# A change to a kernel

A Trainium2 kernel in Tile for eight cores. Each change is traced through the code before it is run; then its result is given, and at the end why.

## The inputs

From the reference program:

~~~python
kernel_name = 'mk_prb_d1_jaxref_r8_17d8d5'
_drawn_inputs = setup_float32
def setup_float32(seed: int=0):
    np.random.seed(seed)
    _w = jnp.asarray
    def _L0_attn_setup():
        import jax, jax.numpy as jnp
        import numpy as np
        D_MODEL = 128
        NUM_HEADS = 16
        D_HEAD = 64
        N_CTX = 256
        BATCH = 4
        NEG_INF = -10000000000.0
        key = jax.random.key(0)
        k1, k2, k3, k4, k5 = jax.random.split(key, 5)
        s = 1.0 / np.sqrt(D_MODEL).astype(np.float32)
        x = jax.random.normal(k1, (BATCH, N_CTX, D_MODEL), dtype=jnp.float32)
        W_K = jax.random.normal(k2, (NUM_HEADS, D_HEAD, D_MODEL), dtype=jnp.float32) * s
        W_Q = jax.random.normal(k3, (NUM_HEADS, D_HEAD, D_MODEL), dtype=jnp.float32) * s
        W_V = jax.random.normal(k4, (NUM_HEADS, D_HEAD, D_MODEL), dtype=jnp.float32) * s
        W_O = jax.random.normal(k5, (D_MODEL, NUM_HEADS * D_HEAD), dtype=jnp.float32) * s
        return {'x': x, 'W_K': W_K, 'W_Q': W_Q, 'W_V': W_V, 'W_O': W_O}
    _L0_attn_in = _L0_attn_setup()
    def _L0_ffn_setup():
        import jax, jax.numpy as jnp
        import numpy as np
        NUM_EXPERTS_TOTAL = 9
        TOP_K = 2
        key = jax.random.key(0)
        k0, k1, k2, k3, k4 = jax.random.split(key, 5)
        B, S, H, I = (2, 256, 128, 352)
        E = NUM_EXPERTS_TOTAL
        x = jax.random.normal(k0, (B, S, H), dtype=jnp.float32)
        Wr = jax.random.normal(k1, (H, E), dtype=jnp.float32) * 0.02
        Wg = jax.random.normal(k2, (E, H, I), dtype=jnp.float32) * 0.02
        Wu = jax.random.normal(k3, (E, H, I), dtype=jnp.float32) * 0.02
        Wd = jax.random.normal(k4, (E, I, H), dtype=jnp.float32) * 0.02
        return {'x': x, 'Wr': Wr, 'Wg': Wg, 'Wu': Wu, 'Wd': Wd}
    _L0_ffn_in = _L0_ffn_setup()
    _d = {'L0_attn_x': _L0_attn_in['x'], 'L0_attn_W_K': _L0_attn_in['W_K'], 'L0_attn_W_Q': _L0_attn_in['W_Q'], 'L0_attn_W_V': _L0_attn_in['W_V'], 'L0_attn_W_O': _L0_attn_in['W_O'], 'L0_ffn_Wr': _L0_ffn_in['Wr'], 'L0_ffn_Wg': _L0_ffn_in['Wg'], 'L0_ffn_Wu': _L0_ffn_in['Wu'], 'L0_ffn_Wd': _L0_ffn_in['Wd']}
    _x0 = _d['L0_attn_x']
    _d['L0_attn_x'] = jax.random.normal(jax.random.fold_in(jax.random.key(0), 1), (2, 1024, 128), dtype=_x0.dtype)
    del _x0
    return _d
def setup_float32(seed=0):
    import zlib
    import numpy as np
    out = dict(_drawn_inputs(seed))
    spreads = {}
    factors = {'L0_ffn_Wr': 8.0, 'L0_ffn_Wg': 8.0, 'L0_ffn_Wu': 8.0, 'L0_ffn_Wd': 8.0}
    for name, (base, spread) in spreads.items():
        noise = np.random.default_rng([zlib.crc32(name.encode()), seed]).standard_normal(out[name].shape)
        drawn = base * np.exp(spread * noise) if base else spread * noise
        out[name] = jnp.asarray(drawn.astype(out[name].dtype))
    for name, factor in factors.items():
        out[name] = (out[name] * factor).astype(out[name].dtype)
    return out
def setup_inputs():
    return {k: jnp.asarray(v).astype(jnp.bfloat16) for k, v in setup_float32(0).items()}
~~~

## The kernel

This version passes the check below.

~~~python
from concourse import bass, mybir
from concourse.libnrt import (
    PhysicalAddress,
    get_dma_mask_from_physical,
    logical_to_physical_core_id,
)
F32 = mybir.dt.float32
BF = mybir.dt.bfloat16
I32 = mybir.dt.int32
U32 = mybir.dt.uint32
AF = mybir.ActivationFunctionType
ALU = mybir.AluOpType
AX = mybir.AxisListType
ET = mybir.EngineType
CORES = 8
GROUP = 4
NE = 9
INTER = 352
N_PRE = 2
LAG = 2
SCORE_BOUND4 = 236.0
def input_shard_spec():
    heads = ("core_b", "hbm")
    return {
        "L0_attn_x": ("core_a", None, None),
        "L0_attn_W_K": (heads, None, None),
        "L0_attn_W_Q": (heads, None, None),
        "L0_attn_W_V": (heads, None, None),
        "L0_attn_W_O": (None, heads),
    }
def _engines(src, dst, want, taken):
    free = get_dma_mask_from_physical(src, dst) & ~taken
    mine = [e for e in range(16) if free >> e & 1][:want]
    assert len(mine) == want
    return sum(1 << e for e in mine)
def _chip(arm):
    rank = arm.logical % CORES
    base = arm.logical - rank
    phys = [
        logical_to_physical_core_id((base + k) % 128, arm.node_id_4, trn_type="TRN2")
        for k in range(CORES)
    ]
    assert phys[rank] == arm.pa.phys
    return rank, phys
def kernel(tc, ins, outs):
    with tc.manual_schedule(engines={ET.PE, ET.Activation, ET.DVE, ET.Pool}):
        _body(tc, ins, outs)
def _body(tc, ins, outs):
    nc = tc.nc
    x, wk, wq, wv, wo = (ins["L0_attn_" + k] for k in ("x", "W_K", "W_Q", "W_V", "W_O"))
    wr, wg, wu, wd = (ins["L0_ffn_" + k] for k in ("Wr", "Wg", "Wu", "Wd"))
    out = outs[0]
    units = [("p", e, None) for e in range(NE)] + [
        ("q", e, e + 1 if e + 1 < NE else None) for e in range(0, NE, 2)
    ]
    cw_d = nc.dram_tensor("cw_d", [NE, 256], BF)
    with (
        tc.sbuf_pool(name="cst", bufs=1) as cst,
        tc.sbuf_pool(name="wrk", bufs=3) as wrk,
        tc.sbuf_pool(name="ptp", bufs=5) as ptp,
        tc.psum_pool(name="ps_s", bufs=2) as ps_s,
        tc.psum_pool(name="ps_z", bufs=2) as ps_z,
        tc.psum_pool(name="ps_m", bufs=2) as ps_m,
        tc.collective(
            replica_groups=[list(range(CORES))],
            shared_outs=[
                (recv := cst.tile([128, GROUP, 256], BF, name="recv"))[:],
                (gath := cst.tile([128, CORES, 256], BF, name="gath"))[:],
            ],
            sems=2,
        ) as cc,
    ):
        xs = cst.tile([128, 8, 128], BF, name="xs")
        xflat = x[0]
        wqs = cst.tile([128, 2, 128], BF, name="wqs")
        wks = cst.tile([128, 2, 128], BF, name="wks")
        wvs = cst.tile([128, 2, 128], BF, name="wvs")
        wos = cst.tile([128, 256], BF, name="wos")
        def load_x(eng, h):
            eng.dma_start(
                out=xs[:, 4 * h : 4 * h + 4, :],
                in_=xflat[512 * h : 512 * h + 512, :].rearrange("(p t) d -> p t d", p=128),
            )
        def load_w(eng, s, w):
            eng.dma_start(out=s[:], in_=w.rearrange("(i j) h d -> (j h) i d", j=2))
        load_x(nc.sync, 0)
        load_w(nc.scalar, wqs, wq)
        load_w(nc.sync, wks, wk)
        load_x(nc.scalar, 1)
        load_w(nc.sync, wvs, wv)
        nc.sync.dma_start(out=wos[:], in_=wo[:, :])
        pid = nc.sync.partition_id()
        xm = cst.tile([128, 2, 128], BF, name="xm")
        nc.sync.dma_start(
            out=xm[:],
            in_=xflat[bass.ds((pid % GROUP) * 256, 256), :].rearrange("(p t) d -> p t d", p=128),
        )
        wrs = cst.tile([128, NE], BF, name="wrs")
        nc.sync.dma_start(out=wrs[:], in_=wr[:, :])
        wgs = cst.tile([128, NE, INTER], BF, name="wgs")
        nc.sync.dma_start(out=wgs[:], in_=wg.rearrange("e d i -> d e i"))
        wus = cst.tile([128, NE, INTER], BF, name="wus")
        nc.sync.dma_start(out=wus[:], in_=wu.rearrange("e d i -> d e i"))
        wds = cst.tile([128, NE, 3, 128], BF, name="wds")
        nc.sync.dma_start(
            out=wds[:, :, 0:2, :], in_=wd[:, 0:256, :].rearrange("e (p c) h -> p e c h", c=2)
        )
        nc.sync.dma_start(
            out=wds[0:96, :, 2, :], in_=wd[:, 256:352, :].rearrange("e p h -> p e h")
        )
        nc.scalar.preload_act_table_set("natural_log_exp_and_others")
        wtile = cst.tile([128, 512], BF, name="wtile")
        nc.vector.memset(wtile[:], 0.0)
        cwp = cst.tile([128, 2, 128], BF, name="cwp")
        nc.vector.memset(cwp[:], 0.0)
        ident = cst.tile([128, 128], BF, name="ident")
        nc.gpsimd.memset(ident[:], 1.0)
        nc.gpsimd.affine_select(
            out=ident[:], in_=ident[:], pattern=[[1, 128]], compare_op=ALU.is_equal,
            fill=0.0, base=0, channel_multiplier=-1,
        )
        eps = cst.tile([128, 1], F32, name="eps")
        nc.gpsimd.memset(eps[:], 1e-5)
        ones_b = cst.tile([128, 128], BF, name="ones_b")
        nc.gpsimd.memset(ones_b[:], 1.0 / 128.0)
        ones_f = cst.tile([128, 1], F32, name="ones_f")
        nc.gpsimd.memset(ones_f[:], 1.0)
        vaug = cst.tile([128, 8, 4, 65], BF, name="vaug")
        nc.gpsimd.memset(vaug[:, :, :, 64:65], 1.0)
        iota9 = cst.tile([128, NE], F32, name="iota9")
        nc.gpsimd.iota(iota9[:], pattern=[[1, NE]], base=0, channel_multiplier=0,
                       allow_small_or_imprecise_dtypes=True)
        def warm(n, size=512):
            wp = ps_z.tile([128, 512], F32, name="z")
            for _ in range(n):
                nc.tensor.matmul(wp[:, 0:size], lhsT=wtile[:, 0:128], rhs=wtile[:, 0:size], start=True, stop=True)
        wqkT = cst.tile([128, 2, 2, 128], BF, name="wqkT")
        wvoT = cst.tile([128, 2, 2, 128], BF, name="wvoT")
        wvT, woT = wvoT[:, 0], wvoT[:, 1]
        xnT = cst.tile([128, 1024], BF, name="xnT")
        st = cst.tile([128, 10, 6], F32, name="st")
        mv = cst.tile([128, 10, 2], F32, name="mv")
        rstd = cst.tile([128, 10], F32, name="rstd")
        xn = cst.tile([128, 8, 128], BF, name="xn")
        QT = cst.tile([128, 2, 1024], BF, name="QT")
        KT = cst.tile([128, 2, 1024], BF, name="KT")
        def stats(src, k0, k1, base):
            for t in range(k0, k1):
                nc.vector.bn_stats(st[:, t, :], src[:, t - base, :])
        def aggr(k0, k1):
            for t in range(k0, k1):
                nc.vector.bn_aggr(mv[:, t, :], st[:, t, :])
        def inv_std(k0, k1):
            nc.scalar.activation(rstd[:, k0:k1], mv[:, k0:k1, 1], AF.Ln, bias=eps[:])
            nc.scalar.activation(rstd[:, k0:k1], rstd[:, k0:k1], AF.Exp, scale=-0.5)
        def normed(eng, dst, src, k):
            eng.tensor_scalar(
                out=dst, in0=src, scalar1=mv[:, k, 0:1], scalar2=rstd[:, k : k + 1],
                op0=ALU.subtract, op1=ALU.mult,
            )
        def project(h, i, qk, eng):
            cols = slice(512 * h, 512 * h + 512)
            pp = ps_m.tile([128, 512], F32, name="m")
            nc.tensor.matmul(pp[:], lhsT=wqkT[:, qk, i, :], rhs=xnT[:, cols], start=True, stop=True)
            dst = (QT, KT)[qk]
            copy(eng, dst[:, i, cols], pp[:])
        def copy(eng, dst, src):
            if eng is nc.scalar:
                eng.copy(dst, src)
            else:
                eng.tensor_copy(dst, src)
        def values(kb, eng):
            pp = ps_m.tile([128, 2, 256], F32, name="m")
            for u in range(2):
                nc.tensor.matmul(
                    pp[:, u, :], lhsT=xnT[:, 128 * (kb + u) : 128 * (kb + u) + 128],
                    rhs=wvT.rearrange("p a b -> p (a b)"), start=True, stop=True,
                )
            copy(eng, vaug[:, kb : kb + 2, :, 0:64], pp[:].rearrange("p u (h d) -> p u h d", d=64))
        warm(4)
        pw = ps_m.tile([128, 2, 2, 128], F32, name="m")
        for k, w in enumerate((wqs, wks)):
            for i in range(2):
                nc.tensor.matmul(pw[:, k, i, :], lhsT=w[:, i, :], rhs=ident[:], start=True, stop=True)
            if k == 0:
                warm(2, 128)
        mm = ps_s.tile([128, 2, 512], F32, name="s")
        for i in range(2):
            for j in range(2):
                r = slice(64 * j, 64 * j + 64)
                nc.tensor.matmul(mm[:, j, 128 * i : 128 * i + 128], lhsT=wqs[r, i, :], rhs=wks[r, i, :],
                                 start=True, stop=True)
        stats(xs, 0, 4, 0)
        aggr(0, 4)
        inv_std(0, 4)
        nc.scalar.copy(wqkT[:], pw[:])
        mb = cst.tile([128, 2, 256], BF, name="mb")
        nc.scalar.copy(mb[:], mm[:, :, 0:256])
        stats(xs, 4, 7, 0)
        warm(2)
        warm(1, 256)
        normed(nc.gpsimd, xn[:, 3, :], xs[:, 3, :], 3)
        for t in range(3):
            normed(nc.vector, xn[:, t, :], xs[:, t, :], t)
        stats(xs, 7, 8, 0)
        aggr(4, 8)
        pts = [ps_z.tile([128, 256], F32, name="z") for _ in range(2)]
        for t in range(4):
            for u in range(2):
                nc.tensor.matmul(pts[u][:].rearrange("d (p t) -> d t p", t=4)[:, t, :], lhsT=xn[:, t, :],
                                 rhs=ident[:, 64 * u : 64 * u + 64], start=True, stop=True)
        nc.scalar.copy(xnT[:, 0:256], pts[0][:])
        nc.vector.tensor_copy(xnT[:, 256:512], pts[1][:])
        inv_std(4, 8)
        for t in range(4, 8):
            normed(nc.gpsimd, xn[:, t, :], xs[:, t, :], t)
        stats(xm, 8, 10, 8)
        aggr(8, 10)
        project(0, 0, 0, nc.vector)
        project(0, 0, 1, nc.scalar)
        warm(2)
        zn = cst.tile([128, 8, 256], BF, name="zn")
        zT = cst.tile([128, 2, 1024], BF, name="zT")
        op = cst.tile([128, GROUP, 2, 128], BF, name="op")
        def project_a(c):
            pt = ps_m.tile([128, 2, 256], BF, name="m")
            for u in range(2):
                for i in range(2):
                    nc.tensor.transpose(pt[:, i, 128 * u : 128 * u + 128],
                                        zn[:, 2 * c + u, 128 * i : 128 * i + 128], ident[:])
            nc.vector.tensor_copy(zT[:, :, 256 * c : 256 * c + 256], pt[:])
        def project_b(c):
            po = ps_m.tile([128, 2, 128], F32, name="m")
            for t in range(2):
                for i in range(2):
                    nc.tensor.matmul(
                        po[:, t, :],
                        lhsT=zT[:, i, 256 * c : 256 * c + 256].rearrange("h (p t) -> h t p", t=2)[:, t, :],
                        rhs=woT[:, i, :], start=i == 0, stop=i == 1,
                    )
            nc.vector.tensor_copy(op[:, c, :, :], po[:])
        def scores(qg, hp, kb):
            q0 = max(512 * qg, 128 * kb)
            n = 512 * qg + 512 - q0
            sp = ps_s.tile([128, 2, 512], F32, name="s")
            for j in range(2):
                r = slice(64 * j, 64 * j + 64)
                nc.tensor.matmul(sp[:, j, 0:n], lhsT=KT[r, hp, 128 * kb : 128 * kb + 128],
                                 rhs=QT[r, hp, q0 : q0 + n], start=True, stop=True)
            pt = ptp.tile([128, 2, 512], BF, name="pt")
            nc.scalar.activation(pt[:, :, 0:n], sp[:, :, 0:n], AF.Exp, scale=0.125)
            if 128 * kb >= 512 * qg:
                nc.gpsimd.affine_select(
                    out=pt[:, :, 0:128], in_=pt[:, :, 0:128], pattern=[[0, 2], [1, 128]],
                    compare_op=ALU.is_ge, fill=0.0, base=0, channel_multiplier=-1,
                )
            return pt, q0
        zps = {}
        def weigh(qg, hp, kb, pt, q0):
            if kb == 0:
                zps[qg, hp] = [ps_z.tile([128, 2, 2, 65], F32, name="z") for _ in range(2)]
            zp = zps[qg, hp]
            for qt in range(q0 // 128, 4 * qg + 4):
                w = qt - 4 * qg
                for j in range(2):
                    nc.tensor.matmul(
                        zp[w // 2][:, w % 2, j, :],
                        lhsT=pt[:, j, 128 * qt - q0 : 128 * qt - q0 + 128],
                        rhs=vaug[:, kb, 2 * hp + j, :],
                        start=kb == 0 and w % 2 == 0 and j == 0,
                        stop=kb == qt and w % 2 == 1 and j == 1,
                        skip_group_check=True,
                    )
            if kb >= 4 * qg and kb % 2:
                v = kb % 4 // 2
                rs = wrk.tile([128, 2, 2, 1], F32, name="rs")
                nc.vector.reciprocal(rs[:], zp[v][:, :, :, 64:65])
                qt = 4 * qg + 2 * v
                nc.vector.tensor_tensor(
                    out=zn[:, qt : qt + 2, 128 * hp : 128 * hp + 128].rearrange("p a (j d) -> p a j d", d=64),
                    in0=zp[v][:, :, :, 0:64],
                    in1=rs[:].to_broadcast([128, 2, 2, 64]),
                    op=ALU.mult,
                )
        okf = cst.tile([1, 4], F32, name="okf")
        oki = cst.tile([1, 1], I32, name="oki")
        g4 = cst.tile([128, 4], F32, name="g4")
        junk = cst.tile([128, 128], BF, name="junk")
        def bound0():
            gg = ps_m.tile([128, 512], F32, name="m")
            for k in range(4):
                m_h = mb[:, k % 2, 128 * (k // 2) : 128 * (k // 2) + 128]
                nc.tensor.matmul(gg[:, 128 * k : 128 * k + 128], lhsT=m_h, rhs=m_h, start=True, stop=True)
            for k in range(4):
                nc.scalar.activation(junk[:], gg[:, 128 * k : 128 * k + 128], AF.Square, accum_out=g4[:, k : k + 1])
        def weights_vo():
            pv = ps_m.tile([128, 2, 2, 128], F32, name="m")
            for i in range(2):
                nc.tensor.matmul(pv[:, 0, i, :], lhsT=wvs[:, i, :], rhs=ident[:], start=True, stop=True)
            for i in range(2):
                nc.tensor.matmul(pv[:, 1, i, :], lhsT=wos[:, 128 * i : 128 * i + 128], rhs=ident[:],
                                 start=True, stop=True)
            nc.vector.tensor_copy(wvoT[:], pv[:])
        def bound():
            g1 = ps_m.tile([128, 512], F32, name="m")
            nc.tensor.matmul(g1[0:1, 0:4], lhsT=ones_f[:], rhs=g4[:], start=True, stop=True)
            nc.vector.tensor_scalar(out=okf[:], in0=g1[0:1, 0:4], scalar1=SCORE_BOUND4, scalar2=None, op0=ALU.is_le)
            nc.vector.tensor_reduce(out=oki[:], in_=okf[:], axis=AX.X, op=ALU.min)
        def second_half():
            pt = ps_m.tile([128, 512], F32, name="m")
            for t in range(4):
                nc.tensor.matmul(pt[:].rearrange("d (p t) -> d t p", t=4)[:, t, :], lhsT=xn[:, 4 + t, :], rhs=ident[:],
                             start=True, stop=True)
            nc.vector.tensor_copy(xnT[:, 512:1024], pt[:])
        xmT = cst.tile([128, 2, 128], F32, name="xmT")
        wrc = cst.tile([128, NE], F32, name="wrc")
        lg = cst.tile([128, 2, NE], F32, name="lg")
        mx = cst.tile([128, 2, 8], F32, name="mx")
        ix = cst.tile([128, 2, 8], U32, name="ix")
        ixf = cst.tile([128, 2, 2], F32, name="ixf")
        dl = cst.tile([128, 2, 1], F32, name="dl")
        w2 = cst.tile([128, 2, 2], F32, name="w2")
        ex = cst.tile([128, 2, 1], F32, name="ex")
        den = cst.tile([128, 2, 1], F32, name="den")
        cw = cst.tile([128, 2, NE], F32, name="cw")
        c2 = cst.tile([128, 2, NE], F32, name="c2")
        xnm = cst.tile([128, 2, 128], BF, name="xnm")
        xmn = cst.tile([128, 256], BF, name="xmn")
        cwT = cst.tile([128, 256], BF, name="cwT")
        cwb = cst.tile([128, NE, 256], BF, name="cwb")
        xe = cst.tile([128, NE, 256], BF, name="xe")
        def route0():
            pt = ps_m.tile([128, 2, 128], BF, name="m")
            for t in range(2):
                nc.tensor.transpose(pt[:, t, :], xm[:, t, :], ident[:])
            nc.vector.tensor_copy(xmT[:], pt[:])
            mu = ps_m.tile([128, NE], F32, name="m")
            nc.tensor.matmul(mu[:], lhsT=ones_b[:], rhs=wrs[:], start=True, stop=True)
            nc.vector.tensor_tensor(out=wrc[:], in0=wrs[:], in1=mu[:], op=ALU.subtract)
        def route1b():
            for t in range(2):
                normed(nc.vector, xnm[:, t, :], xm[:, t, :], 8 + t)
        def route1():
            lp = ps_m.tile([128, 2, NE], F32, name="m")
            for t in range(2):
                nc.tensor.matmul(lp[:, t, :], lhsT=xmT[:, t, :], rhs=wrc[:], start=True, stop=True)
            nc.vector.tensor_copy(lg[:], lp[:])
        def route2():
            for t in range(2):
                nc.vector.max(mx[:, t, :], lg[:, t, :])
            for t in range(2):
                nc.vector.max_index(ix[:, t, :], mx[:, t, :], lg[:, t, :])
            nc.vector.tensor_sub(dl[:], mx[:, :, 1:2], mx[:, :, 0:1])
            nc.vector.tensor_copy(ixf[:], ix[:, :, 0:2])
            nc.vector.tensor_mul(dl[:], dl[:], rstd[:, 8:10].rearrange("p (t o) -> p t o", o=1))
            nc.scalar.activation(ex[:], dl[:], AF.Exp)
        def route2b():
            nc.vector.tensor_scalar(out=den[:], in0=ex[:], scalar1=1.0, scalar2=None, op0=ALU.add)
            nc.vector.reciprocal(w2[:, :, 0:1], den[:])
            nc.vector.tensor_mul(w2[:, :, 1:2], ex[:], w2[:, :, 0:1])
            for t in range(2):
                for k, dst in ((0, cw), (1, c2)):
                    nc.gpsimd.tensor_scalar(out=dst[:, t, :], in0=iota9[:], scalar1=ixf[:, t, k : k + 1],
                                            scalar2=w2[:, t, k : k + 1], op0=ALU.is_equal, op1=ALU.mult)
            nc.gpsimd.tensor_add(cwp[:, :, 0:NE], cw[:], c2[:])
        def route3():
            pt = ps_m.tile([128, 2, 128], BF, name="m")
            for t in range(2):
                nc.tensor.transpose(pt[:, t, :], xnm[:, t, :], ident[:])
            nc.vector.tensor_copy(xmn[:], pt[:].rearrange("p a b -> p (a b)"))
        def route4():
            pt = ps_m.tile([128, 2, 128], BF, name="m")
            for t in range(2):
                nc.tensor.transpose(pt[:, t, :], cwp[:, t, :], ident[:])
            nc.vector.tensor_copy(cwT[0:NE, :], pt[0:NE].rearrange("p a b -> p (a b)"))
            nc.sync.dma_start(out=cw_d[:, :], in_=cwT[0:NE, :])
            nc.sync.dma_start(
                out=cwb[:], in_=cw_d[:, :].rearrange("(o e) t -> o e t", o=1).to_broadcast([128, NE, 256])
            )
        def gated(e0, e1):
            nc.gpsimd.tensor_tensor(
                out=xe[:, e0:e1, :], in0=cwb[:, e0:e1, :],
                in1=xmn[:].rearrange("p (o t) -> p o t", o=1).to_broadcast([128, e1 - e0, 256]), op=ALU.mult,
            )
        def cols(w, e, c):
            if c == 2:
                return w[:, e, 256:352]
            return w[:, e, 0:256].rearrange("d (p c) -> d c p", c=2)[:, c, :]
        def members(unit):
            kind, a, b = unit
            if kind == "p":
                return 128, [(a, 0), (a, 1)]
            return 96, [(a, 2)] + ([(b, 2)] if b is not None else [])
        def first(dst, unit, w, rhs):
            rows, mem = members(unit)
            for k, (e, c) in enumerate(mem):
                nc.tensor.matmul(dst[0:rows, 256 * k : 256 * k + 256], lhsT=cols(w, e, c), rhs=rhs(e),
                                 start=True, stop=True)
            return rows, 256 * len(mem)
        up = {}
        def upward(n_u):
            rows, mem = members(units[n_u])
            pu = ps_m.tile([128, 512], F32, name="m")
            _, n = first(pu, units[n_u], wus, lambda e: xmn[:])
            us = cst.tile([128, 512], BF, name="us%d" % n_u)
            e0, e1 = mem[0][0], mem[-1][0]
            if e0 == e1 and len(mem) == 2:
                g = cwb[0:rows, e0 : e0 + 1, :].to_broadcast([rows, 2, 256])
            else:
                g = cwb[0:rows, e0 : e1 + 1, :]
            nc.vector.tensor_tensor(
                out=us[0:rows, 0:n].rearrange("p (k t) -> p k t", t=256),
                in0=pu[0:rows, 0:n].rearrange("p (k t) -> p k t", t=256), in1=g, op=ALU.mult,
            )
            up[n_u] = us
        S, V = nc.scalar, nc.vector
        fill = {
            0: [weights_vo, lambda: values(0, V), lambda: values(2, S)],
            1: [lambda: project(0, 1, 0, V), lambda: project(0, 1, 1, V)],
            2: [second_half, bound0],
            3: [lambda: project(1, 0, 0, V)],
            4: [route0, bound],
            5: [lambda: inv_std(8, 10), route1],
            6: [route1b],
            7: [route2],
            8: [route2b],
            9: [route3],
            10: [lambda: project(1, 0, 1, V), route4],
            11: [lambda: values(4, V)],
            12: [lambda: values(6, V)],
            13: [lambda: project(1, 1, 0, V)],
            14: [lambda: project_a(0)],
            15: [lambda: project_b(0), lambda: upward(0)],
            16: [lambda: upward(1), lambda: gated(5, 7)],
            17: [lambda: project(1, 1, 1, V), lambda: gated(7, 9)],
            18: [lambda: upward(2), lambda: project_a(1)],
            19: [lambda: upward(3), lambda: project_b(1)],
            20: [lambda: upward(4)],
            21: [lambda: upward(9)],
            22: [lambda: upward(10)],
            23: [lambda: upward(11)],
        }
        steps = [(qg, hp, kb) for qg in range(2) for hp in range(2) for kb in range(4 * qg + 4)]
        live = []
        for k, s in enumerate(steps):
            live.append(s + scores(*s))
            for f in fill.get(k, []):
                f()
            if len(live) > LAG:
                weigh(*live.pop(0))
        hid = {}
        order = [0, 1, 9, 2, 10, 3, 11, 4, 12, 5, 6, 13, 7, 8]
        flip = [0]
        def hidden(n_u):
            unit = units[n_u]
            if n_u in up:
                flip[0] ^= 1
                if flip[0]:
                    pg = ps_m.tile([128, 512], F32, name="m")
                else:
                    pg = ps_s.tile([128, 2, 512], F32, name="s")[:, 0, :]
                u_ap = up[n_u]
            else:
                pgu = ps_s.tile([128, 2, 512], F32, name="s")
                pg, u_ap = pgu[:, 0, :], pgu[:, 1, :]
            rows, n = first(pg, unit, wgs, lambda e: xmn[:])
            if n_u not in up:
                first(u_ap, unit, wus, lambda e: xe[:, e, :])
            gs = wrk.tile([128, 512], BF, name="gs")
            nc.scalar.activation(gs[0:rows, 0:n], pg[0:rows, 0:n], AF.Silu)
            hid[n_u] = rows, n, gs, u_ap
        def mult(n_u):
            rows, n, gs, u_ap = hid[n_u]
            hs = cst.tile([128, 512], BF, name="hs%d" % n_u)
            nc.vector.tensor_tensor(out=hs[0:rows, 0:n], in0=gs[0:rows, 0:n], in1=u_ap[0:rows, 0:n], op=ALU.mult)
            hid[n_u] = hs
        weigh(*live.pop(0))
        project_a(2)
        weigh(*live.pop(0))
        hidden(order[0])
        project_b(2)
        project_a(3)
        hidden(order[1])
        mult(order[0])
        project_b(3)
        mult(order[1])
        ok = nc.values_load(oki[0:1, 0:1], min_val=0, max_val=1)
        with tc.If(ok < 1):
            causal = cst.tile([128, 1920], F32, name="causal")
            nc.gpsimd.memset(causal[:], 3.0e38)
            nc.gpsimd.affine_select(
                out=causal[:], in_=causal[:], pattern=[[-1, 1920]], compare_op=ALU.is_ge,
                fill=-3.0e38, base=896, channel_multiplier=1,
            )
            with tc.For_i(0, 8, 1) as qt:
                qc = cst.tile([128, 2, 128], BF, name="qc")
                nc.vector.tensor_copy(qc[:], QT[:, :, bass.ds(qt * 128, 128)])
                for hh in range(4):
                    r = slice(64 * (hh % 2), 64 * (hh % 2) + 64)
                    sp = ps_s.tile([128, 1024], F32, name="s")
                    for k0 in range(0, 1024, 512):
                        nc.tensor.matmul(sp[:, k0 : k0 + 512], lhsT=qc[r, hh // 2, :],
                                         rhs=KT[r, hh // 2, k0 : k0 + 512], start=True, stop=True)
                    sc = cst.tile([128, 1024], F32, name="sc")
                    nc.vector.tensor_tensor(out=sc[:], in0=sp[:], in1=causal[:, bass.ds(qt * (-128) + 896, 1024)], op=ALU.min)
                    mxr = cst.tile([128, 1], F32, name="mxr")
                    nc.vector.reduce_max(mxr[:], sc[:], axis=AX.X)
                    nc.vector.tensor_scalar(out=sc[:], in0=sc[:], scalar1=mxr[:], scalar2=-3.0e38,
                                            op0=ALU.subtract, op1=ALU.max)
                    pb = cst.tile([128, 1024], BF, name="pb")
                    rsum = cst.tile([128, 1], F32, name="rsum")
                    nc.scalar.activation(pb[:], sc[:], AF.Exp, scale=0.125, accum_out=rsum[:])
                    rin = cst.tile([128, 1], F32, name="rin")
                    nc.vector.reciprocal(rin[:], rsum[:])
                    pT = cst.tile([128, 8, 128], BF, name="pT")
                    tp = ps_m.tile([128, 8, 128], BF, name="m")
                    for kb in range(8):
                        nc.tensor.transpose(tp[:, kb, :], pb[:, 128 * kb : 128 * kb + 128], ident[:])
                    nc.vector.tensor_copy(pT[:], tp[:])
                    zz = ps_z.tile([128, 64], F32, name="z")
                    for kb in range(8):
                        nc.tensor.matmul(zz[:], lhsT=pT[:, kb, :], rhs=vaug[:, kb, hh, 0:64],
                                         start=kb == 0, stop=kb == 7)
                    nc.vector.tensor_scalar(out=zn[:, bass.ds(qt, 1), 64 * hh : 64 * hh + 64],
                                            in0=zz[:].rearrange("p (o d) -> p o d", o=1), scalar1=rin[:],
                                            scalar2=None, op0=ALU.mult)
            for c in range(GROUP):
                project_a(c)
                project_b(c)
            nc.scalar.preload_act_table_set("silu_and_others")
        for arm in tc.SwitchCoreId([ET.Pool], n=512):
            rank, phys = _chip(arm)
            b = rank // GROUP
            taken, sends = 0, []
            for c in range(GROUP):
                dst = phys[GROUP * b + c]
                m = _engines(phys[rank], dst, 4, taken)
                taken |= m
                pa = PhysicalAddress.from_phys(dst)
                sends.append(bass.RemoteDMATransfer(
                    dma_engine_mask=m, srcs=[op[:, c, :, :].rearrange("p t d -> p (t d)")],
                    dsts=[bass.Dst(recv[:, rank % GROUP, :], rid=arm.pa.rid, pnc=pa.pnc, write_sem=cc.sems[0].sem)],
                ))
            cc.remote_dma_fused(sends)
        cc.wait_inc(cc.sems[0], 16, acquire=[recv[:]])
        acc = [ps_z.tile([128, 128], F32, name="z") for _ in range(2)]
        def down(n_u, stop):
            rows, mem = members(units[n_u])
            hs = hid[n_u]
            for k, (e, c) in enumerate(mem):
                for t in range(2):
                    nc.tensor.matmul(
                        acc[t][:], lhsT=hs[0:rows, 256 * k + 128 * t : 256 * k + 128 * t + 128],
                        rhs=wds[0:rows, e, c, :], start=False, stop=stop and k == len(mem) - 1,
                    )
        for t in range(2):
            nc.tensor.matmul(acc[t][:], lhsT=ident[:], rhs=xm[:, t, :], start=True, stop=False)
        for k in range(N_PRE, len(order)):
            hidden(order[k])
            if k > N_PRE:
                mult(order[k - 1])
            if k == 6:
                for src in range(GROUP):
                    for t in range(2):
                        nc.tensor.matmul(acc[t][:], lhsT=ident[:], rhs=recv[:, src, 128 * t : 128 * t + 128],
                                         start=False, stop=False)
            down(order[k - 2], False)
        mult(order[-1])
        down(order[-2], False)
        down(order[-1], True)
        res = cst.tile([128, 256], BF, name="res")
        nc.vector.tensor_copy(res[:, 0:128], acc[0][:])
        nc.scalar.copy(res[:, 128:256], acc[1][:])
        for arm in tc.SwitchCoreId([ET.Pool, ET.SP], n=512):
            rank, phys = _chip(arm)
            masks = [get_dma_mask_from_physical(p, phys[0]) for p in phys]
            pa = PhysicalAddress.from_phys(phys[0])
            cc.remote_dma(gath[:, rank, :], res[:], remote_sem=cc.sems[1], pid=pa.pnc,
                          routing_id=arm.pa.rid, dma_engine_mask=masks[rank])
            if rank == 0:
                cc.wait_inc(cc.sems[1], sum(bin(m).count("1") for m in masks), acquire=[gath[:]])
                nc.sync.dma_start(
                    out=out.rearrange("b (c p t) d -> p (b c) (t d)", c=GROUP, t=2), in_=gath[:]
                )
~~~

## The check

Each version is built for the chip and then run in the instruction-level simulator with its race detector on. The run must end, and the outputs must be finite and agree with the reference within bounds. A version can fail by a data race, a semaphore race, a deadlock, NaN or inf, wrong values, a read of memory that it has not written, or a refusal by the build. The simulator fills memory that was never written with NaN and refuses most reads of bytes that still belong to an earlier tile. Tile gives a tile its slot at its first write; tiles of one tag take their slots in the order in which the code first writes them, while other ready work may be reordered; a deadlock over slots is found when the kernel is built. The race detector takes semaphore waits and drains, with what follows from them, as order. Queue order serves between TensorE's matmuls and transposes, except in the row-tile case below; on another engine it does not order a compute instruction's write after an earlier compute instruction's read, whatever the distance. It also counts as data races, when nothing orders them, two engines on one PSUM bank and 32-partition quadrant, reads included; two matmuls from different row tiles of one tiling mode into one bank and quadrant; and two Pool instructions in which different Q7 cores both read or both write the same 16 partitions, the cores being counted from each operand's start partition. A wait on an engine's compute instruction covers its earlier compute instructions. Most reads of SBUF or PSUM bytes last written under another tensor's name are refused, padding included.

## Change 1, to the kernel above

~~~diff
--- before.py
+++ after.py
@@ -197,7 +197,14 @@
         mb = cst.tile([128, 2, 256], BF, name="mb")
         nc.scalar.copy(mb[:], mm[:, :, 0:256])
         stats(xs, 4, 7, 0)
-        warm(2)
+        pv = ps_m.tile([128, 2, 2, 128], F32, name="m")
+        for i in range(2):
+            nc.tensor.matmul(pv[:, 0, i, :], lhsT=wvs[:, i, :], rhs=ident[:], start=True, stop=True)
+        for i in range(2):
+            nc.tensor.matmul(pv[:, 1, i, :], lhsT=wos[:, 128 * i : 128 * i + 128], rhs=ident[:],
+                             start=True, stop=True)
+        nc.scalar.copy(wvoT[:], pv[:])
+        warm(1)
         warm(1, 256)
         normed(nc.gpsimd, xn[:, 3, :], xs[:, 3, :], 3)
         for t in range(3):
@@ -212,13 +219,25 @@
         nc.scalar.copy(xnT[:, 0:256], pts[0][:])
         nc.vector.tensor_copy(xnT[:, 256:512], pts[1][:])
         inv_std(4, 8)
-        for t in range(4, 8):
+        for t in range(4, 6):
             normed(nc.gpsimd, xn[:, t, :], xs[:, t, :], t)
         stats(xm, 8, 10, 8)
         aggr(8, 10)
         project(0, 0, 0, nc.vector)
         project(0, 0, 1, nc.scalar)
-        warm(2)
+        for t in range(6, 8):
+            normed(nc.vector, xn[:, t, :], xs[:, t, :], t)
+        gg = ps_z.tile([128, 512], F32, name="z")
+        for k in range(4):
+            m_h = mb[:, k % 2, 128 * (k // 2) : 128 * (k // 2) + 128]
+            nc.tensor.matmul(gg[:, 128 * k : 128 * k + 128], lhsT=m_h, rhs=m_h, start=True, stop=True)
+        g4 = cst.tile([128, 4], F32, name="g4")
+        junk = cst.tile([128, 128], BF, name="junk")
+        def square(k):
+            nc.scalar.activation(junk[:], gg[:, 128 * k : 128 * k + 128], AF.Square, accum_out=g4[:, k : k + 1])
+        inv_std(8, 10)
+        square(0)
+        warm(1)
         zn = cst.tile([128, 8, 256], BF, name="zn")
         zT = cst.tile([128, 2, 1024], BF, name="zT")
         op = cst.tile([128, GROUP, 2, 128], BF, name="op")
@@ -284,23 +303,6 @@
                 )
         okf = cst.tile([1, 4], F32, name="okf")
         oki = cst.tile([1, 1], I32, name="oki")
-        g4 = cst.tile([128, 4], F32, name="g4")
-        junk = cst.tile([128, 128], BF, name="junk")
-        def bound0():
-            gg = ps_m.tile([128, 512], F32, name="m")
-            for k in range(4):
-                m_h = mb[:, k % 2, 128 * (k // 2) : 128 * (k // 2) + 128]
-                nc.tensor.matmul(gg[:, 128 * k : 128 * k + 128], lhsT=m_h, rhs=m_h, start=True, stop=True)
-            for k in range(4):
-                nc.scalar.activation(junk[:], gg[:, 128 * k : 128 * k + 128], AF.Square, accum_out=g4[:, k : k + 1])
-        def weights_vo():
-            pv = ps_m.tile([128, 2, 2, 128], F32, name="m")
-            for i in range(2):
-                nc.tensor.matmul(pv[:, 0, i, :], lhsT=wvs[:, i, :], rhs=ident[:], start=True, stop=True)
-            for i in range(2):
-                nc.tensor.matmul(pv[:, 1, i, :], lhsT=wos[:, 128 * i : 128 * i + 128], rhs=ident[:],
-                                 start=True, stop=True)
-            nc.vector.tensor_copy(wvoT[:], pv[:])
         def bound():
             g1 = ps_m.tile([128, 512], F32, name="m")
             nc.tensor.matmul(g1[0:1, 0:4], lhsT=ones_f[:], rhs=g4[:], start=True, stop=True)
@@ -330,13 +332,12 @@
         cwb = cst.tile([128, NE, 256], BF, name="cwb")
         xe = cst.tile([128, NE, 256], BF, name="xe")
         def route0():
-            pt = ps_m.tile([128, 2, 128], BF, name="m")
-            for t in range(2):
-                nc.tensor.transpose(pt[:, t, :], xm[:, t, :], ident[:])
-            nc.vector.tensor_copy(xmT[:], pt[:])
-            mu = ps_m.tile([128, NE], F32, name="m")
-            nc.tensor.matmul(mu[:], lhsT=ones_b[:], rhs=wrs[:], start=True, stop=True)
-            nc.vector.tensor_tensor(out=wrc[:], in0=wrs[:], in1=mu[:], op=ALU.subtract)
+            pt = ps_m.tile([128, 3, 128], F32, name="m")
+            for t in range(2):
+                nc.tensor.matmul(pt[:, t, :], lhsT=xm[:, t, :], rhs=ident[:], start=True, stop=True)
+            nc.tensor.matmul(pt[:, 2, 0:NE], lhsT=ones_b[:], rhs=wrs[:], start=True, stop=True)
+            nc.vector.tensor_copy(xmT[:], pt[:, 0:2, :])
+            nc.vector.tensor_tensor(out=wrc[:], in0=wrs[:], in1=pt[:, 2, 0:NE], op=ALU.subtract)
         def route1b():
             for t in range(2):
                 normed(nc.vector, xnm[:, t, :], xm[:, t, :], 8 + t)
@@ -415,41 +416,38 @@
             up[n_u] = us
         S, V = nc.scalar, nc.vector
         fill = {
-            0: [weights_vo, lambda: values(0, V), lambda: values(2, S)],
-            1: [lambda: project(0, 1, 0, V), lambda: project(0, 1, 1, V)],
-            2: [second_half, bound0],
-            3: [lambda: project(1, 0, 0, V)],
-            4: [route0, bound],
-            5: [lambda: inv_std(8, 10), route1],
-            6: [route1b],
-            7: [route2],
-            8: [route2b],
-            9: [route3],
-            10: [lambda: project(1, 0, 1, V), route4],
-            11: [lambda: values(4, V)],
-            12: [lambda: values(6, V)],
-            13: [lambda: project(1, 1, 0, V)],
-            14: [lambda: project_a(0)],
-            15: [lambda: project_b(0), lambda: upward(0)],
-            16: [lambda: upward(1), lambda: gated(5, 7)],
-            17: [lambda: project(1, 1, 1, V), lambda: gated(7, 9)],
-            18: [lambda: upward(2), lambda: project_a(1)],
-            19: [lambda: upward(3), lambda: project_b(1)],
-            20: [lambda: upward(4)],
-            21: [lambda: upward(9)],
-            22: [lambda: upward(10)],
-            23: [lambda: upward(11)],
+            0: [lambda: square(1), lambda: values(0, V), second_half],
+            1: [lambda: square(2), lambda: values(2, S), lambda: project(1, 0, 0, V)],
+            2: [lambda: square(3), route0],
+            3: [route1],
+            4: [route2, lambda: project(1, 0, 1, V)],
+            5: [route2b, lambda: values(4, V)],
+            6: [route1b, lambda: values(6, V)],
+            7: [route4],
+            8: [route3, bound],
+            9: [lambda: project(0, 1, 0, V)],
+            10: [lambda: project(0, 1, 1, S)],
+            12: [lambda: project(1, 1, 0, V), lambda: gated(1, 2)],
+            13: [lambda: upward(9)],
+            14: [lambda: project(1, 1, 1, V), lambda: gated(2, 3)],
+            15: [lambda: upward(10)],
+            16: [lambda: project_a(0), lambda: gated(3, 5)],
+            17: [lambda: project_b(0), lambda: gated(5, 7)],
+            18: [lambda: project_a(1), lambda: upward(11), lambda: gated(7, 9)],
+            19: [lambda: project_b(1), lambda: upward(12)],
+            20: [lambda: upward(13)],
+            21: [lambda: upward(0)],
         }
-        steps = [(qg, hp, kb) for qg in range(2) for hp in range(2) for kb in range(4 * qg + 4)]
+        steps = [(qg, hp, kb) for hp in range(2) for qg in range(2) for kb in range(4 * qg + 4)]
         live = []
         for k, s in enumerate(steps):
             live.append(s + scores(*s))
-            for f in fill.get(k, []):
+            for f in fill.get(k - 1, []):
                 f()
             if len(live) > LAG:
                 weigh(*live.pop(0))
         hid = {}
-        order = [0, 1, 9, 2, 10, 3, 11, 4, 12, 5, 6, 13, 7, 8]
+        order = [0, 9, 1, 10, 2, 11, 3, 12, 4, 13, 5, 6, 7, 8]
         flip = [0]
         def hidden(n_u):
             unit = units[n_u]
@@ -474,16 +472,17 @@
             hs = cst.tile([128, 512], BF, name="hs%d" % n_u)
             nc.vector.tensor_tensor(out=hs[0:rows, 0:n], in0=gs[0:rows, 0:n], in1=u_ap[0:rows, 0:n], op=ALU.mult)
             hid[n_u] = hs
+        hidden(order[0])
         weigh(*live.pop(0))
+        weigh(*live.pop(0))
+        hidden(order[1])
         project_a(2)
-        weigh(*live.pop(0))
-        hidden(order[0])
+        project_a(3)
         project_b(2)
-        project_a(3)
-        hidden(order[1])
         mult(order[0])
         project_b(3)
         mult(order[1])
+        warm(2)
         ok = nc.values_load(oki[0:1, 0:1], min_val=0, max_val=1)
         with tc.If(ok < 1):
             causal = cst.tile([128, 1920], F32, name="causal")
~~~

### Trace

1. The hunks, in order.
- Hunk 1: `warm(2)` becomes a `pv` tile (tag "m"), four matmuls, `nc.scalar.copy(wvoT[:], pv[:])`, then `warm(1)`.
- Hunk 2: `normed` for t=6,7 moves to VectorE. `gg` becomes a `ps_z` tile (tag "z", one bank, bufs=2), with four matmuls, `inv_std(8, 10)`, `square(0)` and `warm(1)`; `square(k)` is a closure over `gg`.
- Hunk 3: `bound0` and `weights_vo` go, and `g4` and `junk` move up.
- Hunk 4: `route0` uses one F32 "m" tile [128,3,128].
- Hunk 5: the `fill` table is new and read as `fill.get(k - 1, [])`; `steps` loops hp outside qg; `order` is new.
- Hunk 6: the tail order of `weigh`, `hidden` and `project_*` changes, and `warm(2)` comes before the load of `ok`.

2. Hunk 1. `pv` holds 2·2·128·4 = 2048 bytes, one bank. The "m" tiles are then `pw`, `pv`, followed by those of `project`. `pw` is read by `nc.scalar.copy(wqkT[:], pw[:])`, `pv` by the new copy. Both reads precede the first `project` in the code, so two slots serve. `wvs` and `wos` are loaded by the sync queue before use, and `ident` is written by Pool. `values` reads `wvT` only later. This hunk closes.

3. Hunk 2, inputs. `inv_std(8, 10)` reads `mv[:, 8:10, 1]`, written by `aggr(8, 10)` just above, and `eps`. `mb` is complete since `nc.scalar.copy(mb[:], mm[:, :, 0:256])`. The four `gg` matmuls each fill 128 columns, 512 in all, one bank. `xn[:, 6:8]` on VectorE needs `rstd` from `inv_std(4, 8)`, earlier in the code. All are written before they are read.

4. Hunk 2, slots of tag "z". `pts[0]` and `pts[1]` hold both slots until the two copies into `xnT`. Next comes `gg`, in one slot, and then the tile of `warm(1)`, in the other. The warm tile has no reader beyond its own matmul, so it frees at once. `gg` is read by `square(0)`, `square(1)`, `square(2)` and `square(3)`, and its slot is released only after the last. Question: is `square(3)` issued before both slots are wanted?

5. First trips of the step loop, with `LAG = 2`.
- k=0: `scores(0,0,0)`; `fill.get(-1)` is empty; `live` has 1.
- k=1: `scores(0,0,1)`; fill[0] gives `square(1)`, `values(0, V)`, `second_half`; `live` has 2.
- k=2: `scores(0,0,2)`; fill[1] gives `square(2)`, `values(2, S)`, `project(1, 0, 0, V)`; `live` has 3, so `weigh` runs for step 0.
- k=3: `scores(0,0,3)`, then fill[2] gives `square(3)` and `route0`; then `weigh` for step 1.

In `weigh` at k=2, kb is 0, so `zps[qg, hp] = [ps_z.tile(...) for _ in range(2)]` is made. With q0=0 the loop runs qt=0..3, w=0..3. w=0,1 write `zp[0]` and w=2,3 write `zp[1]`: two "z" tiles first written in that one call. Both stay live until their `reciprocal` and multiply, at kb=1 and kb=3. So both slots are needed while `square(3)` stands later in the code.

6. Could `square(3)` still run before those matmuls? The body stands under `tc.manual_schedule(engines={ET.PE, ET.Activation, ET.DVE, ET.Pool})`, which by its name and engine list keeps the code's order on these four engines. On ScalarE, `square(3)` stands behind `nc.scalar.activation(pt[:, :, 0:n], sp[:, :, 0:n], AF.Exp, scale=0.125)` of step 3. That Exp reads `sp`, written by the step 3 `scores` matmuls. On TensorE these stand behind the whole `weigh` of step 0. With the code's order kept on both, neither engine steps round the wait. The ring is:
- the write of `zp[1]` waits for `gg`'s slot;
- that slot waits for `square(3)`;
- `square(3)` waits for Exp 3;
- Exp 3 waits for the step 3 score matmuls;
- those wait for the write of `zp[1]`.

Which slot `zp[0]` gets makes no difference: one of the two tiles must take `gg`'s.

7. Is the index shift really what puts it there? With index 2 in `fill`, a lookup by k would place `square(3)` at k=2 before `weigh`. The printed lookup is `fill.get(k - 1, [])`, so it lands at k=3. Nothing else releases `gg`. The old `bound0` kept `gg` in `ps_m` and issued all four squares at once.

8. Hunk 4. The `route0` tile takes 3·128·4 = 1536 bytes, inside one bank. The matmuls against `ident` write F32 values, and both VectorE instructions have only one PSUM input. `wrs` and `xm` come from DMAs. This closes.

9. Hunk 5, operand order. Steps 0-3 are (qg0,hp0), 4-11 (qg1,hp0), 12-15 (qg0,hp1), 16-23 (qg1,hp1).
- `project(1, 0, 0, V)` at k=2 precedes step 4, and `project(1, 0, 1, V)` at k=5 precedes kb=4 at k=8.
- `project(0, 1, ·)` at k=10 and 11 precedes k=12. `project(1, 1, 0, V)` at k=13 precedes k=16, and `project(1, 1, 1, V)` at k=15 precedes k=20.
- `values(0, V)` at k=1 precedes the first weigh; `values(4, V)` at k=6 precedes the weigh of step 8 at k=10.
- `project_a(1)` at k=19 follows the weigh of step 15 at k=17.
- `route4` at k=8 and `route3` at k=9 precede `gated(1, 2)` at k=13 and `upward(9)` at k=14.
- Key 21, the last, runs at k=22, below 24.

These close.

10. Experts and tail. `up` gets 9, 10, 11, 12, 13 and 0. Units 1-8 read `xe[:, 1:9]`, covered by the `gated` ranges (1,2), (2,3), (3,5), (5,7), (7,9). For the `ps_s` pairs of units 5, 6, 7, 8, each `mult` precedes the second next `hidden`, so two slots serve. The tail `warm(2)` tile follows the last readers of `zp` in the code. These close as well.

11. Weighing. No missing operand or illegal shape was found. The one fault is the ring of step 6. It depends on no timing, only on the code's order being kept under `manual_schedule`; a scheduler free to lift the step 3 scores above the waiting `weigh` would escape it. Slot cycles are found when the kernel is built, before any simulated access. The forecast is a deadlock over the two "z" slots at the first `weigh`, with `gg` still awaiting `square(3)`.

Verdict before the run: it deadlocks (chance of passing: 5 in 100).

### Result

The version deadlocked.

~~~text
concourse.bass_interp.DeadlockException: Deadlock detected!
Tile z_323 (needed by I-328, InstMatmult from kernel.py::285) is waiting for a slot of tag 'z' (without tag= or offset=, a tile's tag is its name) of pool 'ps_z' (bufs=2); all of that tag's slots are held by z_251, z_322.
If the tiles on a line above must be live at the same time, raise bufs= for their tag or give some of them another tag.
Core 0, ins I-329, InstMatmult from kernel.py::285 deadlocked waiting for instruction I-328, InstMatmult from kernel.py::285 to start in instruction I-329
Core 0, ins I-330, InstMatmult from kernel.py::285 deadlocked waiting for instruction I-328, InstMatmult from kernel.py::285 to start in instruction I-330
Core 0, ins I-333, InstMatmult from kernel.py::267 deadlocked waiting for instruction I-331, InstMatmult from kernel.py::285 to start in instruction I-333
Core 0, ins I-334, InstMatmult from kernel.py::267 deadlocked waiting for instruction I-333, InstMatmult from kernel.py::267 to start in instruction I-334
Core 0, ins I-336, InstActivation from kernel.py::270 deadlocked waiting for instruction I-333, InstMatmult from kernel.py::267 to complete in instruction I-336
Core 0, ins I-336, InstActivation from kernel.py::270 deadlocked waiting for instruction I-334, InstMatmult from kernels/t
~~~

## Trying a fix

Step 6 found this ring. z_323 is `zp[1]`, first written by I-328; z_322 is `zp[0]`, and z_251 must be `gg`. I-333/I-334 are the step 3 scores, I-336 their Exp; the message is cut there. `square(3)` must precede the first `weigh`, hence key 1.

~~~diff
--- before.py
+++ after.py
@@ -418,6 +418,6 @@
         fill = {
             0: [lambda: square(1), lambda: values(0, V), second_half],
-            1: [lambda: square(2), lambda: values(2, S), lambda: project(1, 0, 0, V)],
-            2: [lambda: square(3), route0],
+            1: [lambda: square(2), lambda: square(3), lambda: values(2, S), lambda: project(1, 0, 0, V)],
+            2: [route0],
             3: [route1],
             4: [route2, lambda: project(1, 0, 1, V)],
~~~

Key 1 runs at k=2, before the `weigh` of step 0, so `square(3)` stands behind only the Exp of step 2 and needs nothing from the waiting matmuls. `gg` then frees its slot for a `zp` tile. No tile or byte is added, and `g4` is complete well before `bound` at k=9. The remaining risk is a second fault that the build stop hid in the new step order or tail; a recount of the slots of `ps_m`, `ps_s` and `ps_z` shows none. Chance of passing: 90 in 100.

The patched version passed the check.

The pass confirms that `square(3)` in key 1 frees the slot in time; the patched version was not run on a chip. The patch cures the fault and gives up only the spread of one square per step, since two now share k=2. The try's "`square(3)` must precede the first `weigh`" is too strict: the ring needs it ahead of the Exp of step 3. Key 0 would also place it there.

## Why change 1 failed

The rule comes from the code and the message: with `bufs=2` and the order kept, the last reader of the older tile may not stand behind work that waits for the write that needs its slot. Before the change, `gg` was a `ps_m` tile, and `bound0` issued all four squares together, with no loop step between them.

On a chip. The build stops while the instructions are being ordered, so no program exists and nothing reaches a chip.

The trace in hindsight. Steps 5 and 6 decided it: the trip count put the first `weigh` at k=2 and `square(3)` at k=3, and the ring followed. Step 6 took from the name `manual_schedule` that the code's order is kept, and step 11 left open a scheduler that lifts the step 3 scores. The message settles this for TensorE, where the scores wait for the `weigh` matmuls. For ScalarE the printed part shows no wait of `square(3)`; there the order rests on the code, and the patched version's pass agrees with it. Steps 2, 3 and 8 to 10 closed their places, and the patched version passed with those lines unchanged, except that `square(3)` moved from the entry of `route0`, which now stands alone, to that of `project(1, 0, 0, V)`.

To carry over. When a change gives a tile another tag or moves its readers in a kernel whose order is kept, find where its last reader stands, including any index shift in the lookup, and find the first write that needs its slot. Then check that nothing ahead of that reader, on its own engine or through what it waits for, waits for that write.
